# A change to a kernel

A Trainium2 kernel in raw Bass. Each change is traced through the code before it is run; then its result is given, and at the end why.

## The inputs

From the reference program:

~~~python
kernel_name = 'mk_gnn_resnorm_d1_gnn_r32_0fb87e'
~~~

The reference program's inputs, by name, type and shape:

~~~text
x: float32 [3125, 64]
src: int32 [103125]
dst: int32 [103125]
L0_gnn_l0_Wl: float32 [64, 256]
L0_gnn_l0_bl: float32 [256]
L0_gnn_l0_Wr: float32 [64, 256]
L0_gnn_l0_br: float32 [256]
L0_gnn_l0_att: float32 [4, 64]
L0_gnn_l0_bias: float32 [256]
L0_gnn_l1_Wl: float32 [256, 256]
L0_gnn_l1_bl: float32 [256]
L0_gnn_l1_Wr: float32 [256, 256]
L0_gnn_l1_br: float32 [256]
L0_gnn_l1_att: float32 [4, 64]
L0_gnn_l1_bias: float32 [256]
L0_gnn_l2_Wl: float32 [256, 256]
L0_gnn_l2_bl: float32 [256]
L0_gnn_l2_Wr: float32 [256, 256]
L0_gnn_l2_br: float32 [256]
L0_gnn_l2_att: float32 [4, 64]
L0_gnn_l2_bias: float32 [256]
L0_gnn_l3_Wl: float32 [256, 64]
L0_gnn_l3_bl: float32 [64]
L0_gnn_l3_Wr: float32 [256, 64]
L0_gnn_l3_br: float32 [64]
L0_gnn_l3_att: float32 [1, 64]
L0_gnn_l3_bias: float32 [64]
L0_gnn_ln_w: float32 [64]
L0_gnn_ln_b: float32 [64]
~~~

## The kernel

This version passes the check below. Parts that the changes do not touch are left out, as marked.

~~~python
from contextlib import ExitStack
import concourse.bass as bass
from concourse import mybir
F32 = mybir.dt.float32
BF16 = mybir.dt.bfloat16
I32 = mybir.dt.int32
ALU = mybir.AluOpType
ACT = mybir.ActivationFunctionType
AX = mybir.AxisListType
P = 128
CT = 32
GT = 4
NG = CT // GT
HMAX = 4
LAG = NG + 6
BIG = 2.0 ** 100
SLOPE_ATT = 0.2
SLOPE_OUT = 0.01
EPS = 1e-5
PARTS = 3
MG = 7
SV = 18
SP_ = 4
SA = 4
def ceil_div(a, b):
    return -(-a // b)
def lin(c, a, b):
    i, k = c
    return a * k + b if i is None else i * (2 * a) + (a * k + b)
def shift(c, d):
    return (c[0], c[1] + d)
def program(nc, x, src, dst, layers, ln_w, ln_b, out):
    N, F = x.shape
    E = src.shape[0]
    NB = ceil_div(N, P)
    OT = ceil_div(E, P)
    NC = ceil_div(OT + NB - 1, CT)
    NC += NC % 2
    NT = NC * CT
    TG = ceil_div(NT, P)
    NL = len(layers)
    HS = [lay["att"].shape[0] for lay in layers]
    FS = [h * F for h in HS]
    FP = [max(f, P) for f in FS]
    WR = [FP[l] + HS[l] for l in range(NL)]
    WS = [FS[l] + 2 * HS[l] for l in range(NL)]
    KI = [F] + FS[:-1]
    KC = [ceil_div(k, P) for k in KI]
    KP = [min(k, P) for k in KI]
    WROW, WSUM, FMAX = max(WR), max(WS), max(FS)
    AREA = NB * WROW
    EDIV = max(d for d in range(1, P + 1) if E % d == 0)
    EROW = E // EDIV
    LASTN = N - (NB - 1) * P
    NPAD = (OT + 1) * P - E
    W_DMAS = [0]
    for l in range(NL):
        W_DMAS.append(W_DMAS[-1] + 16 * (2 * KC[l] + HS[l]))
    W_DMAS = W_DMAS[1:]
    V_DMAS = 16 * 3
    STARTS = [NB * q // MG for q in range(MG + 1)]
    group_of = [q for q in range(MG) for _ in range(STARTS[q], STARTS[q + 1])]
    with ExitStack() as ctx:
        def sb(name, shape, dt=F32):
            return ctx.enter_context(nc.sbuf_tensor(name, shape, dt))
        def sem(name):
            return ctx.enter_context(nc.semaphore(name))
        def dram(name, shape, dt=F32):
            return nc.dram_tensor(name, shape, dt, kind="Internal").ap()
# ... lines 70 to 77 left out
        xr_parts = sb("xr_parts", [P, PARTS, NB, FMAX], BF16)
        s_self = sb("s_self", [P, NB, HMAX])
        ident = sb("ident", [P, P])
        iota_row = sb("iota_row", [P, P])
        iota_col = sb("iota_col", [P, 1])
# ... lines 83 to 89 left out
        block_row = sb("block_row", [1, NT + 1], I32)
        pen_f = sb("pen_f", [P, NC, P], BF16)
        pen_b = sb("pen_b", [P, NC, P], BF16)
        chunk_cont = sb("chunk_cont", [1, NC])
        row_pen_f = sb("row_pen_f", [1, NC, CT], BF16)
        row_pen_b = sb("row_pen_b", [1, NC, CT], BF16)
        heads_pen_f = sb("heads_pen_f", [1, HMAX, CT + 1])
        heads_pen_b = sb("heads_pen_b", [1, HMAX, CT])
        carry_pen_f = sb("carry_pen_f", [1, NC, CT], BF16)
        carry_pen_b = sb("carry_pen_b", [1, NC, CT], BF16)
        idx = sb("idx", [P, 2, CT], I32)
        locbc = sb("locbc", [P, 2, 2 * GT * P], BF16)
        oht = sb("oht", [P, 2, 2 * GT * P], BF16)
        oh = sb("oh", [P, 2, GT, P])
        relu_z = sb("relu_z", [P, 2, GT, 2, P])
        weighted = sb("weighted", [P, 2, GT, WSUM])
        score = sb("score", [P, P])
        run_fwd = sb("run_fwd", [P, P])
        run_bwd = sb("run_bwd", [P, P])
        edge_max = sb("edge_max", [P, P])
        shifted = sb("shifted", [P, P])
        max_last = sb("max_last", [P, P])
        prob_t = sb("prob_t", [P, P])
        prob_e = sb("prob_e", [P, 2, CT, HMAX])
        max_e = sb("max_e", [P, 2, CT, HMAX])
        run_in = sb("run_in", [1, HMAX, CT + 1])
        run_row = sb("run_row", [1, HMAX, CT + 1])
        back_row = sb("back_row", [1, HMAX, CT])
        carry_f = sb("carry_f", [1, HMAX, CT])
        carry_b = sb("carry_b", [1, HMAX, CT])
        boundary = sb("boundary", [1, 2, HMAX])
        first_hot = sb("first_hot", [1, P])
        carry_col = sb("carry_col", [P, 2 + HMAX])
        rescale = sb("rescale", [P, HMAX])
        bias_out = sb("bias_out", [P, FMAX])
        att_hi = sb("att_hi", [P, FMAX])
        att_lo = sb("att_lo", [P, FMAX])
        att_bd = sb("att_bd", [P, 2, HMAX])
        node_mask = sb("node_mask", [P, NB])
        bias_part = sb("bias_part", [PARTS, 2, 2 * FMAX], BF16)
        bias_rows = sb("bias_rows", [PARTS, 2 * FMAX], BF16)
        ones_rows = sb("ones_rows", [PARTS, P], BF16)
        lnw = sb("lnw", [P, 2, F])
        tiny = sb("tiny", [P, 8])
        ps_z = ctx.enter_context(nc.psum_tensor("ps_z", [P, 2, 2, 512], F32))
        ps_s = ctx.enter_context(nc.psum_tensor("ps_s", [P, 2, 256], F32))
        ps_m = ctx.enter_context(nc.psum_tensor("ps_m", [P, 512], F32))
        ps_o = ctx.enter_context(nc.psum_tensor("ps_o", [P, 2, 512], F32))
        assert 2 * AREA + 4 * FMAX + 8 * NB * HMAX <= 2 * CT * WROW
        spare = ring[:, 2 * AREA:]
        weights = spare[:, 0:4 * FMAX].rearrange("p (k f) -> p k f", k=2)
        small = spare[:, 4 * FMAX:4 * FMAX + 8 * NB * HMAX].rearrange("p (k n) -> p k n", k=8)
        tmp = relu_z[:, :, :, :, :].rearrange("p a t k e -> p (a t k e)").rearrange("p (k f) -> p k f", f=FMAX)
        assert AREA + 4 * FMAX <= CT * WR[0] and max(WR) == WR[0] and (NC - 1) % 2 == 1
        bias_in, bias_rest = (ring[0:PARTS, AREA + k * 2 * FMAX:AREA + (k + 1) * 2 * FMAX] for k in range(2))
        PM_T, PM_L, PM_F, PM_C, PM_B = 0, P, 2 * P, 3 * P, 3 * P + 2
        PM_PROB, PM_MAX = PM_L, PM_F
        dst_in = sem("dst_in")
        padded = sem("padded")
        const_ready = sem("const_ready")
        pool_own = sem("pool_own")
        dve_own = sem("dve_own")
        counts_ready = sem("counts_ready")
        counts_sum = sem("counts_sum")
        runs_ready = sem("runs_ready")
        rows_in = sem("rows_in")
        keys_ready = sem("keys_ready")
        prep_turned = sem("prep_turned")
        prep_taken = sem("prep_taken")
        stored = sem("stored")
        keys_in = sem("keys_in")
        lists_ready = sem("lists_ready")
        x_room = sem("x_room")
        x_in = sem("x_in")
        att_room = sem("att_room")
# ... lines 165 to 203 left out
        sm_v = sem("sm_v")
        sm_p = sem("sm_p")
        sm_a = sem("sm_a")
        row_pen = sem("row_pen")
        prepared = sem("prepared")
# ... lines 209 to 213 left out
        def area(which, width):
            o = which * AREA
            return ring[:, o:o + NB * width].rearrange("p (b f) -> p b f", b=NB)
        def turned_in(l):
            return ring[:, AREA:AREA + KC[l] * NB * P].rearrange("p (k n) -> p k n", k=KC[l])
        x_place = acc[:, :, 0:F]
        def layer_in(l, b, k):
            return x_place[:, b, :] if l == 0 else area(0, WR[l - 1])[:, b, k * P:k * P + KP[l]]
        def bank(b):
            return (ps_o[:, 0, :], ps_o[:, 1, :], ps_s[:, :, :].rearrange("p a b -> p (a b)"), ps_m[:, :])[b % 4]
        def prep(o, n, dt=F32):
            v = ring[:, o:o + n]
            return v if dt == F32 else v.bitcast(dt)
        TP = TG * P
        dst_l, dst_f, junk = prep(0, EROW, I32), prep(EROW, EROW), prep(2 * EROW, EROW)
        PR = 3 * EROW
# ... lines 230 to 241 left out
        blk_i, run_i = prep(o, TG, I32), prep(o + TG, TG, I32)
        key_t = [ring[:, k * NC * P:(k + 1) * NC * P].rearrange("p (c e) -> p c e", c=NC) for k in range(3)]
        o = 3 * NC * P
        first_key, last_key = ring[0:1, o:o + NT + 1], ring[0:1, o + NT + 1:o + 2 * (NT + 1)]
        o += 2 * (NT + 1)
        joined, cont = ring[0:1, o:o + NT], ring[0:1, o + NT:o + 2 * NT + 1]
        def rows(l, x2, t, n):
            s = (x2 * CT + t) * WR[l]
            return ring[:, s:s + n * WR[l]].rearrange("p (t w) -> p t w", t=n)
        def slots(c, old, new):
            def due(g):
                if g < LAG - NG:
                    return (shift(c, -2), g + 2 * NG - LAG) if old else None
                return (shift(c, -1), g + NG - LAG) if new else None
            return [(g, due(g - 1), due(g), due(g + 1)) for g in range(NG)]
        def edge_phase(eng, l, run):
            b = l * NC
            for c, scores, softmax, old, new in ((b, True, False, False, False), (b + 1, True, True, False, True)):
                run((None, c), scores, softmax, slots((None, c), old, new))
            with eng.Fori(0, NC // 2 - 1) as i:
                for k in (2, 3):
                    run((i, b + k), True, True, slots((i, b + k), True, True))
            for c, scores, softmax, old, new in ((b + NC, False, True, True, True), (b + NC + 1, False, False, True, False)):
                run((None, c), scores, softmax, slots((None, c), old, new))
        def blocks_of(eng, l, c, t, n):
            _, v = nc.values_load_multi_w_load_instructions(
                block_row[0:1, bass.ds(local(l, c, CT, t + 1), n)], engines={eng.engine}, min_val=0, max_val=NB - 1,
                skip_runtime_bounds_check_because="a count of block ends not after the tile, of NB - 1 in all")
            return v
        def y_root(q):
            return tiny[:, 6:7] if q == 0 else small[:, 4, 0:NB]
        def par(c):
            return c[1] % 2
        def local(l, c, a, b):
            return lin(shift(c, -l * NC), a, b)
        def at_least(eng, s, value):
            if not isinstance(value, int) or value > 0:
                eng.wait_ge(s, value)
        def broadcast(v, n=P):
            return v.rearrange("(o f) -> o f", o=1).partition_broadcast(n)[:, 0, :]
        @block.sync
        def _(sp):
# ... lines 284 to 295 left out
            for a in (0, (TG * P + 1) * P):
                sp.dma_start(key_d[a:a + P].rearrange("(r e) -> r e", r=1), fpad[0:1, :]).then_inc(stored, 16)
            with nc.allow_non_contiguous_dma(reason="one word per tile, once"):
                sp.wait_ge(keys_ready, 1)
                sp.dma_start(key_d[P:(TG * P + 1) * P].rearrange("(g p e) -> p g e", p=P, e=P),
# ... lines 301 to 309 left out
                for j, s in enumerate((0, -1, 1)):
                    view = key_d[P + s:P + s + NT * P].rearrange("(c t e) -> t c e", t=CT, e=P)
                    for h in range(HMAX):
                        sp.dma_start(key_t[j][h * CT:(h + 1) * CT, :, :], view).then_inc(keys_in, 16)
                sp.dma_start(first_key, key_d[P:(NT + 2) * P].rearrange("(o t e) -> o t e", o=1, e=P)[:, :, 0]).then_inc(keys_in, 16)
# ... lines 315 to 318 left out
            def load_vectors(l):
                lay = layers[l]
                for q, name in enumerate(("bl", "br")):
                    sp.dma_start(bias_in[:, q * FS[l]:(q + 1) * FS[l]], broadcast(lay[name], PARTS)).then_inc(vectors_in, 16)
                sp.dma_start(att_hi[:, 0:FS[l]], broadcast(lay["att"].rearrange("h f -> (h f)"))).then_inc(vectors_in, 16)
            def load_weights(l):
                lay = layers[l]
                if l > 0:
                    sp.wait_ge(prepared, l * NC * NG)
                for q, name in enumerate(("Wl", "Wr")):
                    for k in range(KC[l]):
                        sp.dma_start(weights[0:KP[l], k, q * FS[l]:(q + 1) * FS[l]],
                                     lay[name][k * P:k * P + KP[l], :]).then_inc(weights_in, 16)
                with nc.allow_non_contiguous_dma(reason="a column of attention weights"):
                    for h in range(HS[l]):
                        a = h * F % P
                        sp.dma_start(att_bd[a:a + F, h * F // P, h:h + 1],
                                     lay["att"][h, :].rearrange("(f o) -> f o", o=1)).then_inc(weights_in, 16)
            def local_destinations(l, c, j):
                at_least(sp, oht_ready, lin(c, NG // 2, j - 1))
                sp.dma_start(locbc[:, j % 2, :],
                             loc_d[bass.ds(local(l, c, CT, j * 2 * GT), 2 * GT), :]
                             .rearrange("t e -> (t e)").rearrange("(o f) -> o f", o=1).partition_broadcast(P)[:, 0, :]
                             ).then_inc(loc_in[j % 2], 16)
            sp.wait_ge(att_room, 1)
            load_vectors(0)
            for l in range(NL):
                load_weights(l)
                for q in range(MG):
                    b0, b1 = STARTS[q], STARTS[q + 1]
                    sp.wait_ge(table_ready, l * MG + q + 1)
                    sp.dma_start(table[l][b0 * P:b1 * P, :].rearrange("(b p) f -> p b f", p=P),
                                 area(0, WR[l])[:, b0:b1, :]).then_inc(table_out, 16)
                sp.dma_start(bias_out[:, 0:FS[l]], broadcast(layers[l]["bias"])).then_inc(bias_ready, 16)
                if l == 0:
                    local_destinations(0, (None, 0), 0)
                for c in range(2):
                    for j in range(1, NG // 2 + 1):
                        local_destinations(l, (None, l * NC + c), j)
                with sp.Fori(0, NC // 2 - 1) as i:
                    for k in (2, 3):
                        for j in range(1, NG // 2 + 1):
                            local_destinations(l, (i, l * NC + k), j)
                sp.wait_ge(prepared, (l + 1) * NC * NG - NG)
                if l < NL - 1:
                    load_vectors(l + 1)
                sp.dma_start(area(0, WR[l]), table[l].rearrange("(b p) f -> p b f", p=P)).then_inc(table_again, 16)
            sp.wait_ge(x_again_room, 1)
            sp.dma_start(x_place[:, 0:NB - 1, :], x[0:(NB - 1) * P, :].rearrange("(b p) f -> p b f", p=P)).then_inc(x_in, 16)
            sp.dma_start(x_place[0:LASTN, NB - 1, :], x[(NB - 1) * P:N, :]).then_inc(x_in, 16)
            sp.dma_start(lnw[:, 0, :], broadcast(ln_w)).then_inc(x_in, 16)
            sp.dma_start(lnw[:, 1, :], broadcast(ln_b)).then_inc(x_in, 16)
            sp.wait_ge(result_ready, 1)
            sp.dma_start(out[0:(NB - 1) * P, :].rearrange("(b p) f -> p b f", p=P),
                         area(1, F)[:, 0:NB - 1, :]).then_inc(result_out, 16)
            sp.dma_start(out[(NB - 1) * P:N, :], area(1, F)[0:LASTN, NB - 1, :]).then_inc(result_out, 16)
            sp.wait_ge(result_out, 32)
        @block.gpsimd
        def _(pool):
            n = [0]
            def link(ins):
                n[0] += 1
                ins.then_inc(pool_own, 1)
                pool.wait_ge(pool_own, n[0])
# ... lines 383 to 391 left out
            pool.memset(node_mask[:, :], 1.0)
            link(pool.memset(ident[:, :], 0.0))
            pool.affine_select(out=ident[:, :], in_=ident[:, :], compare_op=ALU.not_equal, fill=1.0, base=0,
                               pattern=[[-1, P]], channel_multiplier=1)
            link(pool.affine_select(out=node_mask[:, :], in_=node_mask[:, :], compare_op=ALU.is_ge, fill=0.0,
# ... lines 397 to 404 left out
            def gather(l, c, first):
                x2 = par(c)
                if not first:
                    pool.wait_ge(scored, lin(c, NG, -NG))
                pool.tensor_copy(idx[:, x2, :], src_e[:, bass.ds(local(l, c, CT, 0), CT)]).then_inc(idx_ready, 1)
                pool.wait_ge(idx_ready, lin(c, 1, 1))
                for g in range(NG):
                    at_least(pool, prepared, lin(c, NG, g + 1 - 2 * NG))
                    pool.sem_inc(pool_go, 1)
                    for k in range(GT):
                        t = g * GT + k
                        pool.indirect_dma_start(rows(l, x2, t, 1)[:, 0, :], None, table[l][:, :],
                                                bass.IndirectOffsetOnAxis(ap=idx[:, x2, t:t + 1], axis=0)
                                                ).then_inc(gathered[x2 * NG + g], 16)
            def node_phase(l):
# ... lines 420 to 426 left out
                link(pool.tensor_tensor(bias_rest[:, 0:2 * fs], bias_rest[:, 0:2 * fs], bias_part[:, 1, 0:2 * fs], ALU.subtract))
                pool.tensor_scalar(bias_rest[:, 0:2 * fs], bias_rest[:, 0:2 * fs], ident[0:PARTS, 2:3], None, ALU.mult)
                link(pool.tensor_scalar(bias_part[:, 0, 0:2 * fs], bias_part[:, 0, 0:2 * fs], ident[0:PARTS, 0:1], None, ALU.mult))
                link(pool.tensor_scalar(bias_part[:, 1, 0:2 * fs], bias_part[:, 1, 0:2 * fs], ident[0:PARTS, 1:2], None, ALU.mult))
                link(pool.tensor_tensor(bias_part[:, 0, 0:2 * fs], bias_part[:, 0, 0:2 * fs], bias_part[:, 1, 0:2 * fs], ALU.add))
                link(pool.tensor_tensor(bias_rows[:, 0:2 * fs], bias_part[:, 0, 0:2 * fs], bias_rest[:, 0:2 * fs], ALU.add))
# ... lines 433 to 448 left out
            def clear(l, q):
                pool.wait_ge(turned, l * NB + STARTS[q + 1])
                pool.memset(acc[:, STARTS[q]:STARTS[q + 1], :], 0.0).then_inc(acc_clear, 1)
            def merge(l, q):
                hh = HS[l]
                if q == 0:
                    pool.wait_ge(table_again, 16 * (l + 1))
                    pool.wait_ge(merge_weights, l + 1)
                b0, b1 = STARTS[q], STARTS[q + 1]
                xs = area(0, WR[l])[:, b0:b1, 0:FS[l]].rearrange("p b (h f) -> p b h f", h=hh)
                w = small[:, 7, :].rearrange("p (b h) -> p b h", b=NB)[:, b0:b1, 0:hh]
                pool.tensor_tensor(xs, xs, w.unsqueeze(3).broadcast_to([P, b1 - b0, hh, F]), ALU.mult).then_inc(self_ready, 1)
            for l in range(NL):
                if l == 0:
                    pool.wait_ge(lists_ready, 1)
                node_phase(l)
                pool.wait_ge(table_out, 16 * MG * (l + 1))
                for c in range(2):
                    gather(l, (None, l * NC + c), l == 0)
                with pool.Fori(0, NC // 2 - 1) as i:
                    for k in (2, 3):
                        gather(l, (i, l * NC + k), False)
            for q in range(MG):
                merge(NL - 1, q)
        @block.scalar
        def _(act):
            def relu(l, c, g):
                v = lin(c, NG, g)
                act.wait_ge(z_ready, lin(c, NG, g + 1))
                at_least(act, scored, lin(c, NG, g - 1))
                nk = FP[l] // P
                act.activation(relu_z[:, g % 2, :, 0:nk, :],
                               ps_z[:, g % 2, :, :].rearrange("p a b -> p (a b)")[:, 0:GT * nk * P]
                               .rearrange("p (t k e) -> p t k e", t=GT, k=nk), ACT.Relu).then_inc(relu_ready, 1)
            def exponentials(l, c):
                act.wait_ge(sm_v, lin(c, SV, 17))
                act.activation(prob_t[:, :], shifted[:, :], ACT.Exp).then_inc(sm_a, 1)
                act.activation(rescale[:, :], carry_col[:, 2:], ACT.Exp).then_inc(sm_a, 1)
            def per_edge(l, c):
                act.wait_ge(sm_p, lin(c, SP_, 4))
                for d, o in ((prob_e, PM_PROB), (max_e, PM_MAX)):
                    act.activation(d[:, par(c), :, :], ps_m[:, o:o + P].rearrange("p (h t) -> p t h", h=HMAX),
                                   ACT.Copy).then_inc(sm_a, 1)
            def row_penalties(l, c):
                at_least(act, sm_v, lin(c, SV, 7 - SV))
                for d, v in ((heads_pen_f[:, :, 1:CT + 1], row_pen_f), (heads_pen_b[:, :, :], row_pen_b)):
                    ins = act.activation(d, v[:, bass.ds(local(l, c, 1, 0), 1), :].broadcast_to([1, HMAX, CT]), ACT.Copy)
                ins.then_inc(row_pen, 1)
            def weight_columns(l, c, g):
                h = HS[l]
                w = weighted[:, g % 2, :, :]
                act.wait_ge(sm_a, lin(c, SA, 4))
                at_least(act, summed, lin(c, CT, GT * (g - 1)))
                t = slice(g * GT, (g + 1) * GT)
                act.activation(w[:, :, 0:h * (F + 1)].rearrange("p t (h f) -> p t h f", h=h)[:, :, :, F],
                               prob_e[:, par(c), t, 0:h], ACT.Copy)
                act.activation(w[:, :, h * (F + 1):h * (F + 2)], max_e[:, par(c), t, 0:h],
                               ACT.Copy).then_inc(columns, 1)
            def run_chunk(l):
                def run(c, scores, soft, plan):
                    for g, _, _, ahead in plan:
                        if soft and g == 5:
                            per_edge(l, shift(c, -1))
                        if scores and g > 0:
                            relu(l, c, g - 1)
                        if soft and g == 0:
                            relu(l, shift(c, -1), NG - 1)
                            row_penalties(l, shift(c, -1))
                        if ahead:
                            weight_columns(l, *ahead)
                        if soft and g == 4:
                            exponentials(l, shift(c, -1))
                return run
            act.wait_ge(lists_ready, 1)
            for l in range(NL):
                for b in range(NB + 2):
                    if b < NB:
                        act.wait_ge(turned, l * NB + b + 1)
                        act.activation(turned_in(l)[0:KP[l], :, b * P:(b + 1) * P],
                                       ps_z[0:KP[l], b % 4 // 2, b % 2, 0:KC[l] * P].rearrange("p (k n) -> p k n", k=KC[l]),
                                       ACT.Copy).then_inc(turned_out, 1)
                    if b >= 1 and b <= NB:
                        act.wait_ge(projected, l * NB + b)
                        act.activation(area(0, WR[l])[:, b - 1, 0:FS[l]], bank(b - 1)[:, 0:FS[l]], ACT.Copy)
                        act.activation(xr_parts[:, 0, b - 1, 0:FS[l]], bank(b - 1)[:, FS[l]:2 * FS[l]], ACT.Copy).then_inc(parted, 1)
                    if b >= 2:
                        act.wait_ge(rest_ready, l * NB + b - 1)
                        act.activation(xr_parts[:, 1, b - 2, 0:FS[l]], tmp[:, 5 + (b - 2) % 3, 0:FS[l]], ACT.Copy).then_inc(second, 1)
                edge_phase(act, l, run_chunk(l))
                act.wait_ge(merge_ready, l + 1)
                for k in (2, 3):
                    ins = act.activation(small[:, k, :], small[:, k, :], ACT.Exp)
                ins.then_inc(merge_exp, 1)
            for q, v in enumerate((tiny[:, 3:4], small[:, 2, 0:NB])):
                act.wait_ge(root_go, q + 1)
                act.activation(y_root(q), v, ACT.Sqrt).then_inc(root_done, 1)
        @block.tensor
        def _(pe):
            pe.wait_ge(const_ready, 2)
            pe.wait_ge(counts_ready, 1)
            pe.matmul(ps_m[:, 0:NB - 1], ones[0:EDIV, :], cnt[0:EDIV, :], start=True, stop=True).then_inc(counts_sum, 1)
            pe.wait_ge(keys_ready, 1)
            for g in range(TG):
                if g >= 2:
                    pe.wait_ge(taken, g - 1)
                for k, w in enumerate((loc_w, src_w)):
                    ins = pe.transpose(ps_o[:, g % 2, k * P:(k + 1) * P], w[:, g * P:(g + 1) * P], ident[:, :])
                ins.then_inc(prep_turned, 1)
            def z_tile(l, c, g, k, blk, scores_of):
                x2, nk = par(c), FP[l] // P
                z = ps_z[:, g % 2, :, :].rearrange("p a b -> p (a b)")
                zk = [z[:, (k * nk + q) * P:(k * nk + q + 1) * P] for q in range(nk)]
# ... lines 561 to 563 left out
                for q in range(nk):
                    pe.matmul(zk[q], rows(l, x2, t, 1)[:, 0, q * P:(q + 1) * P], ident[:, :],
                              is_transpose=True, start=(q == 0), stop=False)
                if scores_of:
                    for j in (((), (0,), (1,), (2, 3)) if nk > 1 else ((), (), (), (0, 1, 2, 3)))[k]:
                        score_tile(l, *scores_of, j)
                if g % 2 == 0 and k == 0:
# ... lines 571 to 578 left out
            def score_tile(l, c, g, k):
                h, nk = HS[l], FP[l] // P
                if k == 0:
                    if g == 0 and not (c[0] is None and c[1] == l * NC):
                        pe.wait_ge(sm_v, lin(shift(c, -1), SV, 1))
                    pe.wait_ge(relu_ready, lin(c, NG, g + 1))
                s = ps_s[:, par(c), g * GT + k:g * GT + k + (h - 1) * CT + 1:CT]
                for q in range(nk):
                    ins = pe.matmul(s, relu_z[:, g % 2, k, q, :], att_bd[:, q, 0:h], start=(q == 0), stop=(q == nk - 1))
                if k == GT - 1:
                    ins.then_inc(scored, 1)
            def softmax(l, c, step):
                pe.wait_ge(sm_v, lin(c, SV, (1, 3, 12, 18)[step]))
                if step == 0:
                    at_least(pe, sm_a, lin(c, SA, 0))
                    ins = pe.transpose(ps_m[:, PM_T:PM_T + P], score[:, :], ident[:, :])
                elif step == 1:
                    pe.transpose(ps_m[0:1, PM_L:PM_L + P], run_fwd[:, P - 1:P], ident[:, :])
                    ins = pe.transpose(ps_m[0:1, PM_F:PM_F + P], run_bwd[:, 0:1], ident[:, :])
                elif step == 2:
                    for q, v in enumerate((carry_f, carry_b)):
                        pe.matmul(ps_m[:, PM_C + q:PM_C + q + 1], v[:, :, :].rearrange("o h t -> o (h t)"),
                                  ones[0:1, 0:1], start=True, stop=True)
                    ins = pe.matmul(ps_m[:, PM_B:PM_B + HMAX], first_hot[:, :], boundary[:, 1, :], start=True, stop=True)
                else:
                    pe.wait_ge(sm_a, lin(c, SA, 1))
                    pe.transpose(ps_m[:, PM_PROB:PM_PROB + P], prob_t[:, :], ident[:, :])
                    ins = pe.transpose(ps_m[:, PM_MAX:PM_MAX + P], max_last[:, :], ident[:, :])
                ins.then_inc(sm_p, 1)
            def sum_tile(l, c, g, k):
                if k == 0:
                    pe.wait_ge(columns, lin(c, NG, g + 1))
                    pe.wait_ge(prepared, lin(c, NG, g + 1))
                at_least(pe, flushed, lin(c, CT, g * GT + k - 1))
                pe.matmul(ps_o[:, k % 2, 0:WS[l]], oh[:, g % 2, k, :], weighted[:, g % 2, k, 0:WS[l]],
                          start=True, stop=True).then_inc(summed, 1)
            def run_chunk(l):
                def run(c, scores, soft, plan):
                    for g, _, sums, _ in plan:
                        scores_of = (c, g - 1) if g > 0 and scores else (shift(c, -1), NG - 1) if g == 0 and soft else None
                        if scores:
                            blks = blocks_of(pe, l, c, g * GT, GT)
                        for k in range(GT):
                            if scores:
                                z_tile(l, c, g, k, blks[k], scores_of)
                            elif scores_of:
                                score_tile(l, *scores_of, k)
                            if sums:
                                sum_tile(l, *sums, k)
                        if soft and 0 < g <= SP_:
                            softmax(l, shift(c, -1), g - 1)
                return run
            def total(q):
                pe.wait_ge(stat_ready, q + 1)
                pe.matmul(ps_m[:, q:q + 1], ones[:, :], tiny[:, q:q + 1], start=True, stop=True).then_inc(stat_sum, 1)
            for l in range(NL):
                if l == 0:
                    pe.wait_ge(x_in, 32)
                pe.wait_ge(att_ready, l + 1)
                for b in range(NB + 1):
                    if b < NB:
                        if b == STARTS[group_of[b]]:
                            pe.wait_ge(h_ready, l * MG + group_of[b] + 1)
                        at_least(pe, turned_out, l * NB + b - 3 if b >= 4 else 0)
                        for k in range(KC[l]):
                            ins = pe.transpose(ps_z[0:KP[l], b % 4 // 2, b % 2, k * P:(k + 1) * P],
                                               layer_in(l, b, k), ident[:, :])
                        ins.then_inc(turned, 1)
                    if b == 0:
# ... lines 648 to 662 left out
        def _(dve):
            n = [0]
            def link(ins):
                n[0] += 1
                ins.then_inc(dve_own, 1)
                dve.wait_ge(dve_own, n[0])
# ... lines 669 to 685 left out
            dve.wait_ge(counts_sum, 1)
            link(dve.tensor_copy(cnt_all, ps_m[:, 0:NB - 1]))
            link(dve.tensor_copy(cint, cnt_all))
            link(dve.tensor_scalar(cint, cint, P.bit_length() - 1, None, ALU.arith_shift_right))
# ... lines 690 to 697 left out
            def wide(v):
                return v.unsqueeze(1).broadcast_to([P, TG, NB - 1])
            link(dve.tensor_tensor(ge3, tile_no[:, :].unsqueeze(2).broadcast_to([P, TG, NB - 1]), wide(cfloor), ALU.is_ge))
            link(dve.tensor_tensor(ged3, ge3, wide(cdelta), ALU.mult))
            link(dve.tensor_reduce(blk_f, ge3, AX.X, ALU.add))
# ... lines 703 to 727 left out
            dve.sem_inc(prep_taken, 1)
            dve.wait_ge(keys_in, 16 * (1 + 3 * HMAX + 2))
            link(dve.tensor_tensor(key_t[1], key_t[0], key_t[1], ALU.not_equal))
            link(dve.tensor_scalar(pen_f[:, :, :], key_t[1], -BIG, None, ALU.mult))
# ... lines 732 to 735 left out
            def penalty(o, v):
                link(dve.tensor_scalar(o, v, -1.0, BIG, ALU.add, ALU.mult))
# ... lines 738 to 749 left out
            def node_phase(l):
# ... lines 751 to 758 left out
                def heads(v):
                    return v.rearrange("p (h f) -> p h f", h=hh)
                for b in range(NB + 1):
# ... lines 762 to 771 left out
                    if b > 0:
                        a = b - 1
                        dve.wait_ge(q_ready, l * NB + a + 1)
                        dve.tensor_reduce(tab[:, a, FP[l]:FP[l] + hh], heads(tmp[:, 3 + a % 2, 0:fs]), AX.X, ALU.add)
                        dve.wait_ge(second, l * NB + a + 1)
                        dve.tensor_tensor(xr_parts[:, 2, a, 0:fs], tmp[:, 5 + a % 3, 0:fs], xr_parts[:, 1, a, 0:fs],
                                          ALU.subtract).then_inc(q_used, 1)
                        dve.wait_ge(self_scored, l * NB + a + 1)
                        dve.tensor_reduce(s_self[:, a, 0:hh], heads(tmp[:, a % 3, 0:fs]), AX.X, ALU.add).then_inc(self_summed, 1)
                    if b < NB:
                        dve.wait_ge(rest_ready, l * NB + b + 1)
                        dve.scalar_tensor_tensor(out=z, in0=z, scalar=0.0, in1=att_hi[:, 0:fs], op0=ALU.max,
                                                 op1=ALU.mult).then_inc(self_scored, 1)
                    if b > 0:
                        if a == STARTS[group_of[a] + 1] - 1:
                            dve.wait_ge(self_summed, l * NB + a + 1)
                            g = slice(STARTS[group_of[a]], a + 1)
                            dve.tensor_tensor(s_self[:, g, 0:hh], s_self[:, g, 0:hh], tab[:, g, FP[l]:FP[l] + hh],
                                              ALU.add).then_inc(table_ready, 1)
                dve.wait_ge(acc_clear, (l + 1) * MG)
            def one_hot_t(l, c, j):
                dve.wait_ge(loc_in[j % 2], lin(c, 32, 16 * (j // 2 + 1)))
                at_least(dve, z_ready, lin(c, NG, 2 * j - 2))
                dve.tensor_scalar(oht[:, j % 2, :], locbc[:, j % 2, :], iota_col[:, 0:1], None,
                                  ALU.is_equal).then_inc(oht_ready, 1)
            def softmax(l, c, step):
                def done(k):
                    dve.wait_ge(sm_v, lin(c, SV, k))
                hh = HS[l]
                cl = local(l, c, 1, 0)
                def of_chunk(v):
                    return v[:, bass.ds(cl, 1)]
                def flat(v):
                    return v.rearrange("p c e -> p (c e)")
                turned_score = ps_m[:, PM_T:PM_T + P]
                if step == 0:
                    dve.wait_ge(scored, lin(c, NG, NG))
                    dve.tensor_tensor(score[:, 0:hh * CT].rearrange("p (h t) -> p h t", h=hh),
                                      ps_s[:, par(c), 0:hh * CT].rearrange("p (h t) -> p h t", h=hh),
                                      rows(l, par(c), 0, CT)[:, :, FP[l]:FP[l] + hh].rearrange("p t h -> p h t"),
                                      ALU.add).then_inc(sm_v, 1)
                elif step == 1:
                    dve.wait_ge(sm_p, lin(c, SP_, 1))
                    dve.tensor_tensor_scan(run_fwd[:, :], flat(of_chunk(pen_f)), turned_score, -BIG,
                                           ALU.add, ALU.max).then_inc(sm_v, 1)
                    dve.tensor_tensor_scan(run_bwd[:, ::-1], flat(of_chunk(pen_b)), turned_score[:, ::-1],
                                           -BIG, ALU.add, ALU.max).then_inc(sm_v, 1)
                elif step == 2:
                    dve.wait_ge(sm_p, lin(c, SP_, 2))
                    dve.tensor_copy(run_in[:, :, 1:CT + 1], ps_m[0:1, PM_L:PM_L + P].rearrange("o (h t) -> o h t", h=HMAX)
                                    ).then_inc(sm_v, 1)
                    dve.tensor_copy(run_in[:, :, 0:1], run_row[:, :, CT:CT + 1]).then_inc(sm_v, 1)
# ... lines 824 to 829 left out
                    dve.tensor_tensor_scan(back_row[:, :, :].rearrange("o h t -> o (h t)")[:, ::-1],
                                           heads_pen_b[:, :, :].rearrange("o h t -> o (h t)")[:, ::-1],
                                           ps_m[0:1, PM_F:PM_F + P][:, ::-1], -BIG,
                                           ALU.add, ALU.max).then_inc(sm_v, 1)
                    done(6)
                    dve.tensor_tensor(carry_f[:, :, :], run_row[:, :, 0:CT],
                                      of_chunk(carry_pen_f).broadcast_to([1, HMAX, CT]), ALU.add).then_inc(sm_v, 1)
                    done(7)
                    dve.tensor_tensor(carry_b[:, :, 0:CT - 1], back_row[:, :, 1:CT],
                                      of_chunk(carry_pen_b)[:, :, 0:CT - 1].broadcast_to([1, HMAX, CT - 1]),
                                      ALU.add).then_inc(sm_v, 1)
                    dve.tensor_tensor(boundary[:, 0, :], run_in[:, :, 0], back_row[:, :, 0],
# ... lines 842 to 845 left out
                    dve.tensor_scalar(first_hot[:, :], iota_row[0:1, :], loc_e[0:1, bass.ds(local(l, c, CT, 0), 1)], None,
                                      ALU.is_equal).then_inc(sm_v, 1)
                else:
                    dve.wait_ge(sm_p, lin(c, SP_, 3))
                    dve.tensor_copy(carry_col[:, :], ps_m[:, PM_C:PM_B + HMAX]).then_inc(sm_v, 1)
                    done(13)
                    dve.tensor_tensor_scan(run_fwd[:, :], flat(of_chunk(pen_f)), turned_score, carry_col[:, 0:1],
                                           ALU.add, ALU.max).then_inc(sm_v, 1)
                    dve.tensor_tensor_scan(run_bwd[:, ::-1], flat(of_chunk(pen_b)), turned_score[:, ::-1],
                                           carry_col[:, 1:2], ALU.add, ALU.max).then_inc(sm_v, 1)
                    done(15)
                    dve.tensor_tensor(edge_max[:, :], run_fwd[:, :], run_bwd[:, :], ALU.max).then_inc(sm_v, 1)
                    done(16)
                    dve.tensor_tensor(shifted[:, :], turned_score, edge_max[:, :], ALU.subtract).then_inc(sm_v, 1)
                    dve.scalar_tensor_tensor(out=max_last[:, ::-1], in0=flat(of_chunk(pen_b)), scalar=-1.0 / BIG,
                                             in1=edge_max[:, ::-1], op0=ALU.mult, op1=ALU.mult).then_inc(sm_v, 1)
            def one_hot(l, c, g):
                dve.tensor_tensor(oh[:, g % 2, :, :], iota_row[:, :].unsqueeze(1).broadcast_to([P, GT, P]),
                                  loc_e[:, bass.ds(local(l, c, CT, g * GT), GT)].unsqueeze(2).broadcast_to([P, GT, P]),
                                  ALU.is_equal)
            def weigh(l, c, g):
                hh = HS[l]
                dve.wait_ge(sm_a, lin(c, SA, 3))
                dve.tensor_tensor(weighted[:, g % 2, :, 0:hh * (F + 1)].rearrange("p t (h f) -> p t h f", h=hh)[:, :, :, 0:F],
                                  rows(l, par(c), g * GT, GT)[:, :, 0:FS[l]].rearrange("p t (h f) -> p t h f", h=hh),
                                  prob_e[:, par(c), g * GT:(g + 1) * GT, 0:hh].unsqueeze(3).broadcast_to([P, GT, hh, F]),
                                  ALU.mult).then_inc(prepared, 1)
            def flush(l, c, t, blk):
                hh = HS[l]
                if t == 0:
                    a = acc[:, bass.ds(blk, 1), 0:hh * (F + 1)].rearrange("p b (h f) -> p (b h) f", h=hh)
                    at_least(dve, flushed, lin(c, CT, 0))
                    dve.tensor_tensor(a, a, rescale[:, 0:hh].unsqueeze(2).broadcast_to([P, hh, F + 1]),
                                      ALU.mult).then_inc(rescaled, 1)
                    dve.wait_ge(rescaled, lin(c, 1, 1))
                a = acc[:, bass.ds(blk, 1), 0:WS[l]].rearrange("p b f -> p (b f)")
                at_least(dve, flushed, lin(c, CT, t))
                dve.wait_ge(summed, lin(c, CT, t + 1))
                dve.tensor_tensor(a, a, ps_o[:, t % 2, 0:WS[l]], ALU.add).then_inc(flushed, 1)
            def run_chunk(l):
                def run(c, scores, soft, plan):
                    for g, before, sums, ahead in plan:
                        if before and sums:
                            blks = blocks_of(dve, l, sums[0], sums[1] * GT - 1, GT)
                        elif sums:
                            blks = (None,) + blocks_of(dve, l, sums[0], sums[1] * GT, GT - 1)
                        elif before:
                            blks = blocks_of(dve, l, before[0], before[1] * GT + GT - 1, 1)
                        if scores and g == 0 and c[0] is None and c[1] == 0:
                            one_hot_t(l, c, 0)
                        if before:
                            flush(l, before[0], before[1] * GT + GT - 1, blks[0])
                        if soft and 0 < g <= 4:
                            softmax(l, shift(c, -1), g - 1)
                        if sums:
                            flush(l, sums[0], sums[1] * GT, blks[1])
                        if scores and g % 2 == 1:
                            one_hot_t(l, c, g // 2 + 1)
                        if ahead:
                            one_hot(l, *ahead)
                        if sums:
                            flush(l, sums[0], sums[1] * GT + 1, blks[2])
                        if ahead:
                            weigh(l, *ahead)
                        if sums:
                            flush(l, sums[0], sums[1] * GT + 2, blks[3])
                return run
            def merge_views(l):
                hh = HS[l]
                def v(k):
                    return small[:, k, :].rearrange("p (b h) -> p b h", b=NB)[:, :, 0:hh]
                return hh, FS[l], v, acc[:, :, 0:hh * (F + 1)].rearrange("p b (h f) -> p b h f", h=hh)
            def merge_weights_of(l):
                hh, fs, v, sums = merge_views(l)
                dve.wait_ge(flushed, (l + 1) * NT)
                l_acc, m_acc, self_ = sums[:, :, :, F], acc[:, :, hh * (F + 1):hh * (F + 2)], s_self[:, :, 0:hh]
                if l == 0 or hh < HMAX:
                    dve.memset(small[:, 2, :], 0.0)
                    link(dve.memset(small[:, 3, :], 0.0))
# ... lines 925 to 937 left out
            def merge(l, q):
                hh, fs, v, sums = merge_views(l)
                b0, b1 = STARTS[q], STARTS[q + 1]
                x_sums = sums[:, b0:b1, :, 0:F]
                y = area(0, WR[l])[:, b0:b1, 0:fs]
                xs = y.rearrange("p b (h f) -> p b h f", h=hh)
                h = y if l < NL - 1 else area(1, F)[:, b0:b1, :]
                if q == 0:
                    dve.wait_ge(bias_ready, 16 * (l + 1))
                link(dve.tensor_tensor(x_sums, x_sums, v(6)[:, b0:b1, :].unsqueeze(3).broadcast_to([P, b1 - b0, hh, F]), ALU.mult))
                dve.wait_ge(self_ready, l * MG + q + 1)
                link(dve.tensor_tensor(xs, x_sums, xs, ALU.add))
                link(dve.tensor_tensor(y, y, bias_out[:, 0:fs].unsqueeze(1).broadcast_to([P, b1 - b0, fs]), ALU.add))
                link(dve.scalar_tensor_tensor(out=h, in0=y, scalar=SLOPE_OUT, in1=y, op0=ALU.mult, op1=ALU.max))
                if l < NL - 1:
                    dve.sem_inc(h_ready, 1)
# ... lines 954 to 965 left out
            def over_nodes(v):
                return v.unsqueeze(1).broadcast_to([P, NB, F])
            def over_features(v):
                return v.unsqueeze(2).broadcast_to([P, NB, F])
            def total(q, v):
                link(dve.tensor_reduce(small[:, 0, 0:NB], v, AX.X, ALU.add))
                link(dve.tensor_tensor(small[:, 0, 0:NB], small[:, 0, 0:NB], node_mask[:, :], ALU.mult))
                link(dve.tensor_reduce(tiny[:, q:q + 1], small[:, 0, 0:NB], AX.X, ALU.add))
                dve.sem_inc(stat_ready, 1)
                dve.wait_ge(stat_sum, q + 1)
                link(dve.tensor_scalar(tiny[:, 2 + q:3 + q], ps_m[:, q:q + 1], 1.0 / (N * F), None, ALU.mult))
            def inverse_root(y, v, t, q):
                dve.sem_inc(root_go, 1)
                dve.wait_ge(root_done, q + 1)
                link(dve.reciprocal(y, y_root(q)))
                link(dve.tensor_tensor(t, y, y, ALU.mult))
                link(dve.tensor_tensor(t, t, v, ALU.mult))
                link(dve.tensor_scalar(t, t, -0.5, 1.5, ALU.mult, ALU.add))
                link(dve.tensor_tensor(y, y, t, ALU.mult))
# ... lines 985 to 1005 left out
LAYERS = 4
PART_NAMES = ["Wl", "bl", "Wr", "br", "att", "bias"]
def kernel(**inputs):
# ... lines 1009 to 1014 left out
    def given(name):
        a = np.ascontiguousarray(inputs[name])
        arrays[f"in_{name}"] = a
        return nc.dram_tensor(f"in_{name}", a.shape, mb.dt.from_np(a.dtype), kind="ExternalInput").ap()
# ... lines 1019 to 1021 left out
    out = nc.dram_tensor("out", x.shape, mb.dt.float32, kind="ExternalOutput").ap()
# ... lines 1023 to 1026 left out
~~~

## The check

Each version is built for the chip and then run in the instruction-level simulator with its race detector on. The run must end, and the outputs must be finite and agree with the reference within bounds. A version can fail by a data race, a semaphore race, a deadlock, NaN or inf, wrong values, a read of memory that it has not written, or a refusal by the build. The simulator fills memory that was never written with NaN and refuses most reads of bytes that still belong to an earlier tile.

## Change 1, to the kernel above

~~~diff
--- before.py
+++ after.py
@@ -21,7 +21,7 @@
 MG = 7
 SV = 18
 SP_ = 4
-SA = 4
+SA = 3
 def ceil_div(a, b):
     return -(-a // b)
 def lin(c, a, b):
@@ -110,7 +110,6 @@
         shifted = sb("shifted", [P, P])
         max_last = sb("max_last", [P, P])
         prob_t = sb("prob_t", [P, P])
-        prob_e = sb("prob_e", [P, 2, CT, HMAX])
         max_e = sb("max_e", [P, 2, CT, HMAX])
         run_in = sb("run_in", [1, HMAX, CT + 1])
         run_row = sb("run_row", [1, HMAX, CT + 1])
@@ -143,7 +142,9 @@
         assert AREA + 4 * FMAX <= CT * WR[0] and max(WR) == WR[0] and (NC - 1) % 2 == 1
         bias_in, bias_rest = (ring[0:PARTS, AREA + k * 2 * FMAX:AREA + (k + 1) * 2 * FMAX] for k in range(2))
         PM_T, PM_L, PM_F, PM_C, PM_B = 0, P, 2 * P, 3 * P, 3 * P + 2
-        PM_PROB, PM_MAX = PM_L, PM_F
+        PM_MAX = PM_F
+        def prob_ps(c):
+            return ps_s[:, par(c), P:2 * P]
         dst_in = sem("dst_in")
         padded = sem("padded")
         const_ready = sem("const_ready")
@@ -486,9 +487,8 @@
                 act.activation(rescale[:, :], carry_col[:, 2:], ACT.Exp).then_inc(sm_a, 1)
             def per_edge(l, c):
                 act.wait_ge(sm_p, lin(c, SP_, 4))
-                for d, o in ((prob_e, PM_PROB), (max_e, PM_MAX)):
-                    act.activation(d[:, par(c), :, :], ps_m[:, o:o + P].rearrange("p (h t) -> p t h", h=HMAX),
-                                   ACT.Copy).then_inc(sm_a, 1)
+                act.activation(max_e[:, par(c), :, :], ps_m[:, PM_MAX:PM_MAX + P].rearrange("p (h t) -> p t h", h=HMAX),
+                               ACT.Copy).then_inc(sm_a, 1)
             def row_penalties(l, c):
                 at_least(act, sm_v, lin(c, SV, 7 - SV))
                 for d, v in ((heads_pen_f[:, :, 1:CT + 1], row_pen_f), (heads_pen_b[:, :, :], row_pen_b)):
@@ -497,11 +497,12 @@
             def weight_columns(l, c, g):
                 h = HS[l]
                 w = weighted[:, g % 2, :, :]
-                act.wait_ge(sm_a, lin(c, SA, 4))
+                act.wait_ge(sm_a, lin(c, SA, SA))
+                act.wait_ge(sm_p, lin(c, SP_, 4))
                 at_least(act, summed, lin(c, CT, GT * (g - 1)))
                 t = slice(g * GT, (g + 1) * GT)
                 act.activation(w[:, :, 0:h * (F + 1)].rearrange("p t (h f) -> p t h f", h=h)[:, :, :, F],
-                               prob_e[:, par(c), t, 0:h], ACT.Copy)
+                               prob_ps(c).rearrange("p (h t) -> p t h", h=HMAX)[:, t, 0:h], ACT.Copy)
                 act.activation(w[:, :, h * (F + 1):h * (F + 2)], max_e[:, par(c), t, 0:h],
                                ACT.Copy).then_inc(columns, 1)
             def run_chunk(l):
@@ -602,7 +603,7 @@
                     ins = pe.matmul(ps_m[:, PM_B:PM_B + HMAX], first_hot[:, :], boundary[:, 1, :], start=True, stop=True)
                 else:
                     pe.wait_ge(sm_a, lin(c, SA, 1))
-                    pe.transpose(ps_m[:, PM_PROB:PM_PROB + P], prob_t[:, :], ident[:, :])
+                    pe.transpose(prob_ps(c), prob_t[:, :], ident[:, :])
                     ins = pe.transpose(ps_m[:, PM_MAX:PM_MAX + P], max_last[:, :], ident[:, :])
                 ins.then_inc(sm_p, 1)
             def sum_tile(l, c, g, k):
@@ -865,10 +866,11 @@
                                   ALU.is_equal)
             def weigh(l, c, g):
                 hh = HS[l]
-                dve.wait_ge(sm_a, lin(c, SA, 3))
+                dve.wait_ge(sm_p, lin(c, SP_, 4))
                 dve.tensor_tensor(weighted[:, g % 2, :, 0:hh * (F + 1)].rearrange("p t (h f) -> p t h f", h=hh)[:, :, :, 0:F],
                                   rows(l, par(c), g * GT, GT)[:, :, 0:FS[l]].rearrange("p t (h f) -> p t h f", h=hh),
-                                  prob_e[:, par(c), g * GT:(g + 1) * GT, 0:hh].unsqueeze(3).broadcast_to([P, GT, hh, F]),
+                                  prob_ps(c).rearrange("p (h t) -> p t h", h=HMAX)[:, g * GT:(g + 1) * GT, 0:hh]
+                                  .unsqueeze(3).broadcast_to([P, GT, hh, F]),
                                   ALU.mult).then_inc(prepared, 1)
             def flush(l, c, t, blk):
                 hh = HS[l]
~~~

### Trace

1. The hunks in order.
- `SA = 4` becomes 3: the `sm_a` count per chunk.
- `prob_e` (SBUF, [P, 2, CT, HMAX]) is removed.
- `PM_PROB` goes. `prob_ps(c)` is new: `ps_s[:, par(c), 128:256]`.
- `per_edge` keeps only the `max_e` copy, so there is one `sm_a` increment where there were two.
- `weight_columns` waits `sm_a` at `lin(c, SA, 3)` and `sm_p` at `lin(c, SP_, 4)`, and reads `prob_ps(c)`.
- PE softmax step 3 writes its transpose to `prob_ps(c)`.
- `weigh` drops its wait on `sm_a` 3, waits `sm_p` 4, and reads `prob_ps(c)` on VectorE.

2. Counts. ScalarE increments `sm_a` per chunk for `prob_t`, for `rescale` and for `max_e`: 3, equal to `SA`. PE step 0 waits `lin(c, SA, 0)`, which for chunk 1 is 3, all of chunk 0. PE step 3 waits `lin(c, SA, 1)`, the `prob_t` exponential. `sm_p` still rises by 4 per chunk. The numbers agree.

3. Placement. `ps_s` is [P, 2, 256] fp32, so 2 * 256 * 4 = 2048 bytes, one bank holding both parities. Scores take columns 0:128 of each half (`g * GT + k + (h - 1) * CT`, at most 127), probabilities 128:256. No bytes overlap. The transpose is 128 fp32 columns inside one bank. `weigh` has one PSUM input and one SBUF input, which VectorE may take, and its output is SBUF.

4. Can a score matmul's `start=True` harm the probabilities? The PSUM page of the Trainium skill says first_mm clears bits, not data. The transpose in step 3 falls after whole score groups (each tile's q loop ends with its stop), so no accumulation is open when it is issued. The values survive.

5. Is `prob_ps` reused too early? `LAG` is 14 and `NG` 8, so in run c the sums are (c-2, g+2) for g = 0..5 and (c-1, g-6) for g = 6, 7. Step 3 for chunk c-1 is at g = 4 of run c and overwrites chunk c-3's values. Chunk c-3's last sums were at g = 5 of run c-1, where PE waited `prepared` and `columns` to `lin(c-3, NG, 8)`. Both readers had finished, so reuse is ordered.

6. Can the new waits deadlock? `weigh(c-1, 0)` is issued on VectorE at g = 5 of run c. PE step 3 is at the end of g = 4 and needs `sm_v` 18, from VectorE's g = 4 work, and `sm_a` 1, from ScalarE's g = 4 exponentials. Nothing there depends on g = 5, so it proceeds.

7. What did the removed wait of `weigh` carry? `sm_a` 3 implied that `prob_t` (1) and `rescale` (2) were done. `rescale` is read by VectorE in `flush` at t == 0: `dve.tensor_tensor(a, a, rescale[:, 0:hh]...)`. Before it stands only `at_least(dve, flushed, lin(c, CT, 0))`, VectorE's own count; `dve.wait_ge(summed, ...)` comes after it. Does another chain order ScalarE's `act.activation(rescale...)` before this read?

8. Trace run c = 1 of layer 0 (`old` False, `new` True), softmax of chunk 0. VectorE at g = 4 runs step 3, raising `sm_v` to 18. ScalarE at g = 4 runs `relu(1, 3)`, then `prob_t` (`sm_a` = 1), then `rescale` (`sm_a` = 2). PE at the end of g = 4 waits `sm_a` >= 1, transposes, and brings `sm_p` to 4. VectorE at g = 5 runs `one_hot_t(1, 3)`, waiting `z_ready` at lin(1, 8, 4) = 12, PE work of g = 3, then `weigh(0, 0)` on `sm_p` 4. At g = 6 `before` is None because `due(5)` needs `old`, so `flush(0, 0)` comes straight away and reads `rescale`. Nothing VectorE has waited on lies after `sm_a` = 2: PE's last ScalarE knowledge at that point is `relu_ready` 12 (`relu(1, 3)`, issued before the exponentials) and `sm_a` 1. The write of `rescale` and its read are unordered.

9. A middle run, c = 3: at g = 6 VectorE first flushes tile 31 of chunk 1. PE issued that sum at g = 5, after the score tile of (3, 4), which waited `relu_ready` for `relu(3, 4)`, queued on ScalarE after `rescale`. ScalarE is strict FIFO, so there the chain closes by accident. In run b + NC `scores` is False: no score tile at g = 5, and `columns` for (c-2, 7) is issued before `exponentials`. The read is open again.

10. Bank sharing. The original PE `score_tile` waits `sm_v` 1 of the previous chunk at g == 0 although the parities differ, which keeps its writes off the bank while VectorE reads it. Now at g = 5 of run c VectorE's `weigh(c-1, 0)` reads bank `ps_s` after `sm_p` 4, while PE issues `score_tile(c, 4)` after `relu_ready` only. Does anything make one wait for the other? `sum_tile` of (c-1, 0) waits `prepared`, but it is at g = 6, after all g = 5 score tiles. No line orders them.

11. ScalarE's `weight_columns(c-1, 0)` reads the same bank after `sm_a` 3 and `sm_p` 4, with no relation to `weigh`. The PSUM page states that any two different engines on one bank and quadrant at once collide, reads against reads and disjoint columns included. All 128 partitions are used, so quadrants do not separate them. The eight groups of every chunk repeat this.

12. Other reads: `max_e` is covered by `sm_a` 3. The next `ps_m` transpose waits all `sm_a` of the previous chunk, so `per_edge` is finished. Parts of `z_tile` and VectorE `softmax` are left out; no printed wait there touches the VectorE instructions between `weigh(0, 0)` and `flush(0, 0)`.

13. Weighing. Values, counts, space and legality hold. Two ordering faults remain: the `ps_s` bank is shared by PE writes, VectorE reads and ScalarE reads from g = 5 of run 1 of layer 0, and `rescale` is read at g = 6 of that run without any wait covering its write. The bank conflict is met first, and both are the same kind. The forecast is a data race.

Verdict before the run: it fails with a data race (chance of passing: 5 in 100).

### Result

The version failed with a data race.

~~~text
PsumBankConflict: PSUM bank conflict (core 0): Activation READ(ps_s) and the earlier DVE READ(ps_s) both use PSUM bank 4, partitions 0-31, and nothing orders them: the earlier instruction is DVE instruction #298 and engine Activation is only synchronized with DVE instructions through #295.
Prior Instruction I-31959 : DVE TensorTensor wait:S[sm_p]>=4 out=[dt.float32@weighted_set:[[2112, 128], [264, 4], [65, 4], [1, 64]]] in=[dt.float32@ring_set:[[16640, 128], [260, 4], [1, 256]], dt.float32@ps_s_set+128:[[512, 128], [1, 4], [32, 4], [0, 64]]] op=AluOpType.mult  update:S[prepared]++1
Current Instruction I-3487 : ACT Activation wait:S[sm_p]>=4 out=[dt.float32@weighted_set+64:[[2112, 128], [264, 4], [65, 4]]] in=[dt.float32@ps_s_set+128:[[512, 128], [1, 4], [32, 4]], 0, 1, 0] func=ActivationFunctionType.Copy 
~~~

## Trying a fix

Steps 10 and 11 found this fault: ScalarE's `weight_columns` and VectorE's `weigh` both read `ps_s+128` in bank 4 after `sm_p` >= 4. Activation knows VectorE only through #295, not the read #298. A repair must order all three engines on that bank, including softmax step 0, and cover `rescale` (steps 7 to 9).

~~~diff
--- before.py
+++ after.py
@@ -499,4 +499,5 @@
                 w = weighted[:, g % 2, :, :]
                 act.wait_ge(sm_a, lin(c, SA, SA))
+                act.wait_ge(prepared, lin(c, NG, g + 1))
                 act.wait_ge(sm_p, lin(c, SP_, 4))
                 at_least(act, summed, lin(c, CT, GT * (g - 1)))
@@ -808,4 +809,5 @@
                 if step == 0:
                     dve.wait_ge(scored, lin(c, NG, NG))
+                    at_least(dve, columns, lin(c, NG, NG - LAG + 2))
                     dve.tensor_tensor(score[:, 0:hh * CT].rearrange("p (h t) -> p h t", h=hh),
                                       ps_s[:, par(c), 0:hh * CT].rearrange("p (h t) -> p h t", h=hh),
@@ -868,4 +870,8 @@
                 hh = HS[l]
                 dve.wait_ge(sm_p, lin(c, SP_, 4))
+                score_count = lin(c, NG, g + LAG - 1)
+                if c[0] is None:
+                    score_count = min(score_count, (l + 1) * NC * NG)
+                dve.wait_ge(scored, score_count)
                 dve.tensor_tensor(weighted[:, g % 2, :, 0:hh * (F + 1)].rearrange("p t (h f) -> p t h f", h=hh)[:, :, :, 0:F],
                                   rows(l, par(c), g * GT, GT)[:, :, 0:FS[l]].rearrange("p t (h f) -> p t h f", h=hh),
@@ -878,4 +884,5 @@
                     a = acc[:, bass.ds(blk, 1), 0:hh * (F + 1)].rearrange("p b (h f) -> p (b h) f", h=hh)
                     at_least(dve, flushed, lin(c, CT, 0))
+                    dve.wait_ge(sm_a, lin(c, SA, 2))
                     dve.tensor_tensor(a, a, rescale[:, 0:hh].unsqueeze(2).broadcast_to([P, hh, F + 1]),
                                       ALU.mult).then_inc(rescaled, 1)
~~~

Each slot now runs the score tiles, then `weigh`, then `weight_columns`; the next score tile waits for a `relu` queued behind the columns. Step 0 waits for the columns of slot 0, and `flush` waits for `rescale`. The count `g + LAG - 1` names the current slot and is capped where scores end. `weigh` needs no later PE work, so no cycle shows in printed lines. The left-out waits of `z_tile` remain the main risk, but a pass is likelier. Chance of passing: 80 in 100.

The patched version passed the check.

The pass confirms the four waits together; the patched version was not run on a chip. By the printed lines they cure the fault with probabilities still read from PSUM. No hunk was tested alone, so the `rescale` wait and the step 0 wait are not proven by runs. Given up is the overlap of `weigh`, `weight_columns` and the score tiles of a slot. The cap on `scored` covers runs that issue no further scores.

## Why change 1 failed

The rule is on the PSUM page of the Trainium skill: no two different engines may use one bank and quadrant at once, reads against reads included. Before the change both consumers read `prob_e` in SBUF, and ScalarE alone read them from PSUM, in `ps_m`, to make that copy; the `sm_a` wait of `weigh` covered `rescale` too.

A chip can be harmed: the page reports `PSUM_COLLISION`, status 1004 and mostly wrong data for colliding readers when the accesses coincide.

The trace in hindsight. Step 11 decided it: ScalarE's read has "no relation to `weigh`", on one bank. The result settles that the read pair is unordered. The PE write against the VectorE read of step 10, and the `rescale` read of steps 7 to 9, were never reported: the simulator stopped first. By the printed lines both hold. The patched version orders both, with the `scored` wait in `weigh` and the `sm_a` wait in `flush`. It also covers a pair that the trace did not name, the read of scores in softmax step 0 against `weight_columns`. Step 12 rightly left the unseen parts of `z_tile` and `softmax` open.

To carry over. When an SBUF copy of a PSUM result is removed so that several engines read PSUM directly, check every pair of engines on that bank and quadrant, reads included, and list what else the replaced semaphore wait had covered.
